# A change to a kernel

A Trainium2 kernel in Tile for eight cores. Each change is traced through the code before it is run; then its result is given, and at the end why.

## The inputs

From the reference program:

~~~python
kernel_name = 'mk_cond_seq_d2_seqx_r4_ef5251'
~~~

The reference program's inputs, by name, type and shape, before any split over the cores:

~~~text
x: bfloat16 [64, 64, 256]
cond_1024: bfloat16 [64, 256]
L0_cond_W_qkv: bfloat16 [256, 768]
L0_cond_b_qkv: bfloat16 [768]
L0_cond_W_proj: bfloat16 [256, 256]
L0_cond_b_proj: bfloat16 [256]
L0_cond_W_fc1: bfloat16 [256, 1024]
L0_cond_b_fc1: bfloat16 [1024]
L0_cond_W_fc2: bfloat16 [1024, 256]
L0_cond_b_fc2: bfloat16 [256]
L0_cond_W_ada: bfloat16 [256, 1536]
L0_cond_b_ada: bfloat16 [1536]
L1_cond_w_proj: bfloat16 [512, 256]
L1_cond_b_proj: bfloat16 [512]
L1_cond_rms_weight: bfloat16 [256]
~~~

## The kernel

This version passes the check below.

~~~python
import concourse.tile as tile
from concourse import mybir
BF = mybir.dt.bfloat16
F32 = mybir.dt.float32
U32 = mybir.dt.uint32
ALU = mybir.AluOpType
ACT = mybir.ActivationFunctionType
AX = mybir.AxisListType
NT = 4
MAGIC = 12582912.0
def input_shard_spec():
    dp = ("core_a", "core_b", "hbm")
    return {"x": (dp, None, None), "cond_1024": (dp, None)}
def kernel(tc: tile.TileContext, ins: dict, outs: list) -> None:
    nc = tc.nc
    V, S, T, G = nc.vector, nc.scalar, nc.tensor, nc.gpsimd
    out = outs[0]
    ET = mybir.EngineType
    with tc.sbuf_pool(name="const", bufs=1) as cp, tc.sbuf_pool(name="work", bufs=3) as wp, tc.psum_pool(
        name="ps", bufs=4
    ) as pp, tc.psum_pool(name="psl", bufs=1) as pl:
        def ps(shape, dt=F32):
            return pp.tile(shape, dt, name="s")
        every = [cp.tile([128, 8, 256], BF, name=f"every{t}") for t in range(NT)]
        with tc.collective(
            replica_groups=[list(range(8))], shared_outs=[e[:] for e in every], sems=NT
        ) as cc, tc.manual_schedule(engines={ET.PE, ET.Activation, ET.DVE, ET.Pool, ET.SP}):
            c_sb = cp.tile([8, 256], BF, name="c_sb")
            nc.sync.dma_start(out=c_sb[:], in_=ins["cond_1024"][:, :])
            w_ada = cp.tile([128, 2, 1536], BF, name="w_ada")
            ada_in = ins["L0_cond_W_ada"][:, :].rearrange("(k p) f -> p k f", p=128)
            nc.sync.dma_start(out=w_ada[:, :, 0:512], in_=ada_in[:, :, 0:512])
            x_sb = cp.tile([128, NT, 256], BF, name="x_sb")
            xin = ins["x"][:, :, :].rearrange("(t b) n f -> (b n) t f", b=2)
            nc.sync.dma_start(out=x_sb[:, 0:2, :], in_=xin[:, 0:2, :])
            def load_w(name, cols, kt, eng=nc.sync):
                w = cp.tile([128, kt, cols], BF, name="w_" + name)
                eng.dma_start(out=w[:], in_=ins[name][:, :].rearrange("(k p) f -> p k f", p=128))
                return w
            def load_row(name, n, eng):
                r = cp.tile([1, n], BF, name="r_" + name)
                eng.dma_start(out=r[:], in_=ins[name][:].unsqueeze(0))
                return r
            r_ada = load_row("L0_cond_b_ada", 1536, nc.scalar)
            r_qkv = load_row("L0_cond_b_qkv", 768, nc.scalar)
            w_qkv = load_w("L0_cond_W_qkv", 768, 2)
            nc.sync.dma_start(out=x_sb[:, 2:4, :], in_=xin[:, 2:4, :])
            nc.sync.dma_start(out=w_ada[:, :, 512:1536], in_=ada_in[:, :, 512:1536])
            w_pr = load_w("L0_cond_W_proj", 256, 2)
            w_l1 = load_w("L1_cond_w_proj", 256, 4)
            w_f1 = load_w("L0_cond_W_fc1", 1024, 2)
            w_f2 = load_w("L0_cond_W_fc2", 256, 8)
            ident = cp.tile([128, 128], BF, name="ident")
            V.memset(ident[:], 1.0)
            G.affine_select(
                out=ident[:], in_=ident[:], pattern=[[-1, 128]], base=0, channel_multiplier=1,
                compare_op=ALU.is_equal, fill=0.0,
            )
            busy = cp.tile([128, 512], BF, name="busy")
            V.memset(busy[:].bitcast(U32), 0)
            def keep_warm(n, cols=512):
                p = ps([128, 512])
                for _ in range(n):
                    T.matmul(p[:, 0:cols], busy[:, 0:128], busy[:, 0:cols], start=True, stop=True)
            ones = cp.tile([1, 8], BF, name="ones")
            V.memset(ones[:], 1.0)
            twos = cp.tile([1, 8], BF, name="twos")
            V.memset(twos[:], 2.0)
            mhalf = cp.tile([128, 4], F32, name="mhalf")
            V.memset(mhalf[:], -0.5)
            ones32 = cp.tile([128, 128], F32, name="ones32")
            V.memset(ones32[:], 1.0)
            keep_warm(8)
            nm = [cp.tile([128, 128], BF, name=f"nm{i}") for i in range(2)]
            for n in nm:
                V.memset(n[:].bitcast(U32), 0)
            pb = cp.tile([128, 256], BF, name="pb")
            b1 = cp.tile([128, 1024], BF, name="b1")
            b2 = cp.tile([128, 256], BF, name="b2")
            V.memset(b1[:].bitcast(U32), 0)
            sel = cp.tile([128, 8, 64], BF, name="sel")
            for r in range(2):
                rr = slice(64 * r, 64 * r + 64)
                G.tensor_copy(sel[rr, :, :], ident[rr, 64 * r : 64 * r + 8].unsqueeze(2).to_broadcast([64, 8, 64]))
            vbf = cp.tile([128, NT * 544], BF, name="vbk")
            vbk = vbf[:].rearrange("p (t b j a d) -> p t b j a d", t=NT, b=2, j=8, a=2, d=17)
            G.memset(vbf[:].bitcast(U32), 0)
            for par in range(2):
                G.memset(vbk[64 * par : 64 * par + 64, :, :, :, par, 16:17].rearrange("p t b j o -> p (t b j) o"), 1.0)
            mv1 = cp.tile([128, NT, 2], F32, name="mv1")
            rs1 = cp.tile([128, NT], F32, name="rs1")
            def ln1_stats(ts):
                for t in ts:
                    st = wp.tile([128, 6], F32, name="st")
                    V.bn_stats(st[:], x_sb[:, t, :])
                    V.bn_aggr(mv1[:, t, :], st[:])
                a, b = ts[0], ts[-1] + 1
                ve = wp.tile([128, NT], F32, name="ve1")
                V.tensor_scalar(ve[:, a:b], mv1[:, a:b, 1], 1e-6, None, op0=ALU.add)
                G.tensor_tensor(rs1[:, a:b], ve[:, a:b], mhalf[:, a:b], op=ALU.pow)
            gate = cp.tile([128, NT, 2, 256], BF, name="gate")
            ab = cp.tile([128, NT, 2, 256], BF, name="ab")
            def token_rows(dst, rows):
                for t in range(NT):
                    for b in range(2):
                        i = 2 * t + b
                        nc.sync.dma_start(
                            out=dst[64 * b : 64 * b + 64, t, :, :].rearrange("p g f -> p (g f)"),
                            in_=rows[i : i + 1, :, :].rearrange("p g f -> p (g f)").unsqueeze(1).to_broadcast([1, 64, 512]),
                        )
            K = {}
            def bias_T(p, row, two, ms):
                for i, m in enumerate(ms):
                    T.matmul(
                        p[:, i, :], row[:, 128 * m : 128 * m + 128], two[:], start=(i == 0), stop=False,
                        skip_group_check=True,
                    )
            def main_T(p, w, rhs, ms):
                for i, m in enumerate(ms):
                    for k in range(2):
                        T.matmul(
                            p[:, i, :], w[:, k, 128 * m : 128 * m + 128], rhs[:, k, :], start=False, stop=(k == 1),
                            skip_group_check=True,
                        )
            def setup():
                th = cp.tile([8, 256], F32, name="th")
                S.activation(th[:], c_sb[:], ACT.Tanh, scale=0.5)
                sil = cp.tile([8, 256], BF, name="sil")
                V.scalar_tensor_tensor(sil[:], th[:], 1.0, c_sb[:], op0=ALU.add, op1=ALU.mult)
                mask = cp.tile([128, 4], F32, name="mask")
                V.tensor_reduce(
                    mask[:], ident[:].rearrange("p (r v i) -> p v r i", r=2, v=4), axis=AX.XY, op=ALU.add
                )
                K["mask"] = mask
                pa = ps([128, 4, 8])
                bias_T(pa, r_ada, twos, [2, 3, 0, 1])
                p = ps([128, 2, 8], BF)
                for k in range(2):
                    T.transpose(p[:, k, :], sil[:, 128 * k : 128 * k + 128], ident[0:8, 0:8])
                silT = cp.tile([128, 2, 8], BF, name="silT")
                S.copy(silT[:], p[:])
                ln1_stats([0, 1])
                main_T(pa, w_ada, silT, [2, 3, 0, 1])
                s1p = cp.tile([128, 2, 8], F32, name="s1p")
                V.tensor_scalar(s1p[:], pa[:, 0:2, :], 0.5, 1.0, op0=ALU.mult, op1=ALU.add)
                sh1 = cp.tile([128, 2, 8], BF, name="sh1")
                V.tensor_scalar(sh1[:], pa[:, 2:4, :], 0.5, None, op0=ALU.mult)
                K["s1p"] = s1p
                yield
                p = ps([128, 4, 8])
                bias_T(p, r_qkv, ones, [0, 1, 4, 5])
                main_T(p, w_qkv, sh1, [0, 1, 4, 5])
                qb = cp.tile([128, 2, 8], F32, name="qb")
                V.tensor_copy(qb[:], p[:, 0:2, :])
                vb = cp.tile([128, 2, 8], BF, name="vb")
                V.tensor_copy(vb[:], p[:, 2:4, :])
                K["qb"] = qb
                ln1_stats([2, 3])
                r_pr = load_row("L0_cond_b_proj", 256, nc.scalar)
                r_f1 = load_row("L0_cond_b_fc1", 1024, nc.scalar)
                G.memset(pb[:].bitcast(U32), 0)
                G.memset(b2[:].bitcast(U32), 0)
                G.dma_start(out=b2[0:8, :], in_=ins["L0_cond_b_fc2"][:].partition_broadcast(8))
                bl1 = cp.tile([8, 512], BF, name="bl1")
                G.dma_start(out=bl1[:], in_=ins["L1_cond_b_proj"][:].partition_broadcast(8))
                rms8 = cp.tile([8, 256], BF, name="rms8")
                G.dma_start(out=rms8[:], in_=ins["L1_cond_rms_weight"][:].partition_broadcast(8))
                yield
                grow = cp.tile([8, 2, 256], BF, name="grow")
                p = ps([8, 2, 256])
                for i, c0 in enumerate([512, 1280]):
                    T.matmul(
                        p[:, i, :], twos[:], r_ada[:, c0 : c0 + 256], start=(i == 0), stop=False, skip_group_check=True
                    )
                for i, c0 in enumerate([512, 1280]):
                    for k in range(2):
                        T.matmul(
                            p[:, i, :], silT[:, k, :], w_ada[:, k, c0 : c0 + 256], start=False, stop=(k == 1),
                            skip_group_check=True,
                        )
                S.activation(grow[:], p[:], ACT.Copy, scale=0.5)
                token_rows(gate, grow)
                wabs = cp.tile([128, 1], F32, name="wabs")
                wjunk = cp.tile([128, 1024], BF, name="wjunk")
                S.activation(wjunk[:], w_l1[:].rearrange("p m k -> p (m k)"), ACT.Abs, accum_out=wabs[:])
                yield
                p = ps([8, 256])
                T.matmul(p[:], ones[:], r_pr[:], start=True, stop=False)
                for k in range(2):
                    T.matmul(p[:], vb[:, k, :], w_pr[:, k, :], start=False, stop=(k == 1))
                V.tensor_copy(pb[0:8, :], p[:])
                yield
                p = ps([128, 4, 8])
                bias_T(p, r_ada, twos, [6, 7, 8, 9])
                main_T(p, w_ada, silT, [6, 7, 8, 9])
                s2p = cp.tile([128, 2, 8], F32, name="s2p")
                V.tensor_scalar(s2p[:], p[:, 2:4, :], 0.5, 1.0, op0=ALU.mult, op1=ALU.add)
                sh2 = cp.tile([128, 2, 8], BF, name="sh2")
                V.tensor_scalar(sh2[:], p[:, 0:2, :], 0.5, None, op0=ALU.mult)
                K["s2p"] = s2p
                p = ps([128, 1])
                T.matmul(p[:], ones32[:], wabs[:], start=True, stop=True)
                wmean = cp.tile([128, 1], F32, name="wmean")
                V.tensor_scalar(wmean[:], p[:], 1.0 / 131072.0, 1e-5, op0=ALU.mult, op1=ALU.max)
                wsc = cp.tile([128, 1], F32, name="wsc")
                V.reciprocal(wsc[:], wmean[:])
                wr = cp.tile([128, 1024], F32, name="wr")
                wq = cp.tile([128, 4, 256], BF, name="wq")
                G.tensor_scalar(wr[:], w_l1[:].rearrange("p m k -> p (m k)"), wsc[:], MAGIC, op0=ALU.mult, op1=ALU.add)
                yield
                for h in range(2):
                    f = slice(512 * h, 512 * h + 512)
                    p = ps([8, 512])
                    T.matmul(p[:], ones[:], r_f1[:, f], start=True, stop=False)
                    for k in range(2):
                        T.matmul(p[:], sh2[:, k, :], w_f1[:, k, f], start=False, stop=(k == 1))
                    S.copy(b1[0:8, f], p[:])
                    if h == 0:
                        G.tensor_scalar(wr[:], wr[:], MAGIC, 1.0, op0=ALU.subtract, op1=ALU.min)
                        yield
                G.tensor_scalar(wq[:].rearrange("p m k -> p (m k)"), wr[:], -1.0, None, op0=ALU.max)
                cmx = cp.tile([8, 1], F32, name="cmx")
                V.tensor_reduce(cmx[:], c_sb[:], axis=AX.X, op=ALU.max, apply_absolute_value=True)
                cinv = cp.tile([8, 1], F32, name="cinv")
                V.tensor_scalar(cinv[:], cmx[:], 1e-5, 1.0 / 127.0, op0=ALU.max, op1=ALU.mult)
                csc = cp.tile([8, 1], F32, name="csc")
                V.reciprocal(csc[:], cinv[:])
                fac = cp.tile([8, 1], F32, name="fac")
                V.tensor_tensor(fac[:], cinv[:], wmean[0:8, :], op=ALU.mult)
                cr = cp.tile([8, 256], F32, name="cr")
                G.tensor_scalar(cr[:], c_sb[:], csc[:], MAGIC, op0=ALU.mult, op1=ALU.add)
                G.tensor_scalar(cr[:], cr[:], MAGIC, 127.0, op0=ALU.subtract, op1=ALU.min)
                cq = cp.tile([8, 256], BF, name="cq")
                G.tensor_scalar(cq[:], cr[:], -128.0, None, op0=ALU.max)
                yield
                wqT = cp.tile([128, 2, 512], BF, name="wqT")
                for k in range(2):
                    p = ps([128, 512], BF)
                    for m in range(4):
                        T.transpose(p[:, 128 * m : 128 * m + 128], wq[:, m, 128 * k : 128 * k + 128], ident[:])
                    S.copy(wqT[:, k, :], p[:])
                p = ps([128, 2, 8], BF)
                for k in range(2):
                    T.transpose(p[:, k, :], cq[:, 128 * k : 128 * k + 128], ident[0:8, 0:8])
                cqT = cp.tile([128, 2, 8], BF, name="cqT")
                V.tensor_copy(cqT[:], p[:])
                yield
                p = ps([8, 512])
                for k in range(2):
                    T.matmul(p[:], cqT[:, k, :], wqT[:, k, :], start=(k == 0), stop=(k == 1))
                emb = cp.tile([8, 512], F32, name="emb")
                V.scalar_tensor_tensor(emb[:], p[:], fac[:], bl1[:], op0=ALU.mult, op1=ALU.add)
                arow = cp.tile([8, 2, 256], BF, name="arow")
                G.tensor_scalar(emb[:, 0:256], emb[:, 0:256], 1.0, None, op0=ALU.add)
                G.tensor_tensor(arow[:, 0, :], emb[:, 0:256], rms8[:], op=ALU.mult)
                G.tensor_copy(arow[:, 1, :], emb[:, 256:512])
                token_rows(ab, arow)
                yield
            def transpose256(z):
                p = ps([128, 2, 128], BF)
                for k in range(2):
                    T.transpose(p[:, k, :], z[:, 128 * k : 128 * k + 128], ident[:])
                return p
            def modT(z, sc, t):
                p = transpose256(z)
                h = wp.tile([128, 2, 128], BF, name="hT")
                V.tensor_tensor(
                    h[:].rearrange("p k (b n) -> p k b n", b=2),
                    p[:].rearrange("p k (b n) -> p k b n", b=2),
                    sc[:, :, 2 * t : 2 * t + 2].unsqueeze(3).to_broadcast([128, 2, 2, 64]),
                    op=ALU.mult,
                )
                return h
            of = out[:, :, :].rearrange("(r t b) n f -> t (b n) r f", r=8, b=2)
            def ln1_z(t):
                z = cp.tile([128, 256], BF, name=f"z{t}")
                zeng = V if t == 0 else G
                zeng.tensor_scalar(
                    z[:], x_sb[:, t, :], mv1[:, t, 0:1], rs1[:, t : t + 1], op0=ALU.subtract, op1=ALU.mult
                )
                return z
            def run_tile(t):
                hT = modT(zs[t], K["s1p"], t)
                yield
                pq = ps([128, 4, 128])
                for m in range(4):
                    for k in range(2):
                        T.matmul(
                            pq[:, m, :], w_qkv[:, k, 128 * m : 128 * m + 128], hT[:, k, :],
                            start=(k == 0), stop=(k == 1),
                        )
                qT = wp.tile([128, 2, 128], BF, name="qT")
                V.tensor_tensor(
                    qT[:].rearrange("p m (b n) -> p m b n", b=2),
                    pq[:, 0:2, :].rearrange("p m (b n) -> p m b n", b=2),
                    K["qb"][:, :, 2 * t : 2 * t + 2].unsqueeze(3).to_broadcast([128, 2, 2, 64]),
                    op=ALU.add,
                )
                kv = wp.tile([128, 2, 2, 4, 64], BF, name="kv")
                for v in range(4):
                    S.activation(
                        kv[:, :, :, v, :].rearrange("p m b n -> p (m b) n"),
                        pq[:, 2:4, :].rearrange("p m (b n) -> p (m b) n", n=64), ACT.Copy,
                        scale=K["mask"][:, v : v + 1],
                    )
                pv = ps([128, 2, 8, 16])
                for b in range(2):
                    for k in range(2):
                        for par in range(2):
                            wv = w_qkv[:, k, 512:768].rearrange("p (j a d) -> p j a d", a=2, d=16)[:, :, par, :]
                            T.matmul(
                                pv[64 * par : 64 * par + 64, b, :, :], hT[:, k, 64 * b : 64 * b + 64], wv,
                                start=(k == 0), stop=(k == 1),
                            )
                for par in range(2):
                    pr = slice(64 * par, 64 * par + 64)
                    S.copy(vbk[pr, t, :, :, par, 0:16], pv[pr, :, :, :])
                yield
                A = pl.tile([128, 2, 512], F32, name="A")
                for mt in range(2):
                    for r in range(2):
                        for b in range(2):
                            rr = slice(64 * r, 64 * r + 64)
                            tb = slice(64 * b, 64 * b + 64)
                            T.matmul(
                                A[tb, r, 256 * mt : 256 * mt + 256], qT[rr, mt, tb],
                                kv[rr, mt, b, :, :].rearrange("p v n -> p (v n)"),
                                start=(mt == 0), stop=(mt == 1), skip_group_check=True,
                            )
                n = nm[t % 2]
                with nc.allow_low_precision("the row maximum rounded to bf16"):
                    V.tensor_reduce(
                        n[:].rearrange("p (r c) -> p r c", r=2)[:, :, 0:8],
                        A[:].rearrange("p r (h m) -> p r h m", m=64), axis=AX.X, op=ALU.max, negate=True,
                    )
                B = pl.tile([128, 2, 4, 128], F32, name="B")
                for mt in range(2):
                    for vp in range(2):
                        for b in range(2):
                            for r in range(2):
                                rr = slice(64 * r, 64 * r + 64)
                                tb = slice(64 * b, 64 * b + 64)
                                T.matmul(
                                    B[:, r, 2 * mt + vp, tb],
                                    kv[rr, mt, b, 2 * vp : 2 * vp + 2, :].rearrange("p v n -> p (v n)"), qT[rr, mt, tb],
                                    start=(mt + vp + b == 0), stop=False, skip_group_check=True,
                                )
                yield
                pn = ps([128, 128], BF)
                T.transpose(pn[:], n[:], ident[:])
                nmT = wp.tile([128, 128], BF, name="nmT")
                V.tensor_copy(nmT[:], pn[:])
                yield
                for c in range(4):
                    for r in range(2):
                        rr = slice(64 * r, 64 * r + 64)
                        T.matmul(
                            B[:, r, c, :], sel[rr, 2 * c : 2 * c + 2, :].rearrange("p v n -> p (v n)"), nmT[rr, :],
                            start=False, stop=(c == 3), skip_group_check=True,
                        )
                E = wp.tile([128, 8, 128], BF, name="E")
                S.activation(
                    E[:].rearrange("p c n -> p (c n)"), B[:].rearrange("p r c n -> p (r c n)"), ACT.Exp, scale=0.25
                )
                yield
                po = ps([128, 8, 2, 17])
                for j in range(8):
                    mt, r, vp = j // 4, (j // 2) % 2, j % 2
                    c = 4 * r + 2 * mt + vp
                    for b in range(2):
                        tb = slice(64 * b, 64 * b + 64)
                        T.matmul(po[tb, j, :, :], E[:, c, tb], vbk[:, t, b, j, :, :], start=True, stop=True)
                rec = wp.tile([128, 8, 2], F32, name="rec")
                V.reciprocal(rec[:], po[:, :, :, 16])
                o = wp.tile([128, 256], BF, name="o")
                V.tensor_tensor(
                    o[:].rearrange("p (j a d) -> p j a d", a=2, d=16), po[:, :, :, 0:16],
                    rec[:].unsqueeze(3).to_broadcast([128, 8, 2, 16]), op=ALU.mult,
                )
                yield
                p = transpose256(o)
                oT = wp.tile([128, 2, 128], BF, name="oT")
                S.copy(oT[:], p[:])
                yield
                tok = sel[:, 2 * t : 2 * t + 2, :].rearrange("p b n -> p (b n)")
                p = ps([128, 256])
                T.matmul(p[:], tok, pb[:], start=True, stop=False)
                for k in range(2):
                    T.matmul(p[:], oT[:, k, :], w_pr[:, k, :], start=False, stop=(k == 1))
                x2 = wp.tile([128, 256], BF, name="x2", bufs=4)
                gp = wp.tile([128, 256], BF, name="gp")
                V.tensor_tensor(gp[:], p[:], gate[:, t, 0, :], op=ALU.mult)
                G.tensor_tensor(x2[:], gp[:], x_sb[:, t, :], op=ALU.add)
                yield
                st = wp.tile([128, 6], F32, name="st")
                V.bn_stats(st[:], x2[:])
                mv = wp.tile([128, 2], F32, name="mv")
                V.bn_aggr(mv[:], st[:])
                ve = wp.tile([128, 2], F32, name="ve")
                V.tensor_scalar(ve[:, 0:1], mv[:, 1:2], 1e-6, None, op0=ALU.add)
                G.tensor_tensor(ve[:, 1:2], ve[:, 0:1], mhalf[:, 0:1], op=ALU.pow)
                yield
                z = wp.tile([128, 256], BF, name="z2")
                V.tensor_scalar(z[:], x2[:], mv[:, 0:1], ve[:, 1:2], op0=ALU.subtract, op1=ALU.mult)
                hT = modT(z, K["s2p"], t)
                yield
                g = wp.tile([128, 8, 128], BF, name="g")
                p = pl.tile([128, 8, 128], F32, name="A" if t % 2 == 0 else "B")
                for h in range(2):
                    for m in range(4 * h, 4 * h + 4):
                        f = slice(128 * m, 128 * m + 128)
                        T.matmul(p[:, m, :], b1[:, f], tok, start=True, stop=False)
                        for k in range(2):
                            T.matmul(p[:, m, :], w_f1[:, k, f], hT[:, k, :], start=False, stop=(k == 1))
                    hs = slice(4 * h, 4 * h + 4)
                    S.activation(g[:, hs, :], p[:, hs, :], ACT.Gelu_apprx_tanh)
                yield
                p = ps([128, 256])
                T.matmul(p[:], tok, b2[:], start=True, stop=False)
                for m in range(8):
                    T.matmul(p[:], g[:, m, :], w_f2[:, m, :], start=False, stop=(m == 7))
                gp = wp.tile([128, 256], BF, name="gp2")
                V.tensor_tensor(gp[:], p[:], gate[:, t, 1, :], op=ALU.mult)
                x3 = wp.tile([128, 256], BF, name="x3")
                V.tensor_tensor(x3[:], gp[:], x2[:], op=ALU.add)
                sq = wp.tile([128, 256], BF, name="sq")
                ms = wp.tile([128, 3], F32, name="ms")
                S.activation(sq[:], x3[:], ACT.Square, scale=1.0 / 16.0, accum_out=ms[:, 0:1])
                yield
                xa = wp.tile([128, 256], BF, name="xa")
                V.tensor_tensor(xa[:], x3[:], ab[:, t, 0, :], op=ALU.mult)
                V.tensor_scalar(ms[:, 1:2], ms[:, 0:1], 1e-6, None, op0=ALU.add)
                G.tensor_tensor(ms[:, 2:3], ms[:, 1:2], mhalf[:, 0:1], op=ALU.pow)
                yield
                mine = wp.tile([128, 256], BF, name="mine", bufs=4)
                V.scalar_tensor_tensor(mine[:], xa[:], ms[:, 2:3], ab[:, t, 1, :], op0=ALU.mult, op1=ALU.add)
                inc = cc.remote_dma_broadcast_einops(
                    every[t][:], mine[:], remote_sem=cc.sems[t], repeat="R p f -> S p R f"
                )
                cc.wait_inc(cc.sems[t], inc, acquire=[every[t][:]])
                nc.sync.dma_start(out=of[t], in_=every[t][:])
                yield
            st = setup()
            next(st)
            zs = [ln1_z(0)]
            gens = [run_tile(t) for t in range(NT)]
            next(gens[0])
            next(st)
            zs += [ln1_z(t) for t in (1, 2, 3)]
            for k in range(1, 20):
                for t in (range(NT) if k != 10 else reversed(range(NT))):
                    if 0 <= k - 2 * t < 14:
                        next(gens[t])
                next(st, None)
~~~

## The check

Each version is built for the chip and then run in the instruction-level simulator with its race detector on. The run must end, and the outputs must be finite and agree with the reference within bounds. A version can fail by a data race, a semaphore race, a deadlock, NaN or inf, wrong values, a read of memory that it has not written, or a refusal by the build. The simulator fills memory that was never written with NaN and refuses most reads of bytes that still belong to an earlier tile. Tile gives a tile its slot at its first write; tiles of one tag take their slots in the order in which the code first writes them, while other ready work may be reordered; a deadlock over slots is found when the kernel is built.

## Change 1, to the kernel above

~~~diff
--- before.py
+++ after.py
@@ -139,7 +139,7 @@
                     T.transpose(p[:, k, :], sil[:, 128 * k : 128 * k + 128], ident[0:8, 0:8])
                 silT = cp.tile([128, 2, 8], BF, name="silT")
                 S.copy(silT[:], p[:])
-                ln1_stats([0, 1])
+                ln1_stats([0])
                 main_T(pa, w_ada, silT, [2, 3, 0, 1])
                 s1p = cp.tile([128, 2, 8], F32, name="s1p")
                 V.tensor_scalar(s1p[:], pa[:, 0:2, :], 0.5, 1.0, op0=ALU.mult, op1=ALU.add)
@@ -155,7 +155,6 @@
                 vb = cp.tile([128, 2, 8], BF, name="vb")
                 V.tensor_copy(vb[:], p[:, 2:4, :])
                 K["qb"] = qb
-                ln1_stats([2, 3])
                 r_pr = load_row("L0_cond_b_proj", 256, nc.scalar)
                 r_f1 = load_row("L0_cond_b_fc1", 1024, nc.scalar)
                 G.memset(pb[:].bitcast(U32), 0)
@@ -274,7 +273,7 @@
             of = out[:, :, :].rearrange("(r t b) n f -> t (b n) r f", r=8, b=2)
             def ln1_z(t):
                 z = cp.tile([128, 256], BF, name=f"z{t}")
-                zeng = V if t == 0 else G
+                zeng = V if t < 2 else G
                 zeng.tensor_scalar(
                     z[:], x_sb[:, t, :], mv1[:, t, 0:1], rs1[:, t : t + 1], op0=ALU.subtract, op1=ALU.mult
                 )
@@ -282,17 +281,19 @@
             def run_tile(t):
                 hT = modT(zs[t], K["s1p"], t)
                 yield
-                pq = ps([128, 4, 128])
-                for m in range(4):
-                    for k in range(2):
-                        T.matmul(
-                            pq[:, m, :], w_qkv[:, k, 128 * m : 128 * m + 128], hT[:, k, :],
-                            start=(k == 0), stop=(k == 1),
-                        )
+                pk = ps([128, 2, 128])
+                pq = ps([128, 2, 128])
+                for dst, c0 in ((pk, 256), (pq, 0)):
+                    for m in range(2):
+                        for k in range(2):
+                            T.matmul(
+                                dst[:, m, :], w_qkv[:, k, c0 + 128 * m : c0 + 128 * m + 128], hT[:, k, :],
+                                start=(k == 0), stop=(k == 1),
+                            )
                 qT = wp.tile([128, 2, 128], BF, name="qT")
                 V.tensor_tensor(
                     qT[:].rearrange("p m (b n) -> p m b n", b=2),
-                    pq[:, 0:2, :].rearrange("p m (b n) -> p m b n", b=2),
+                    pq[:].rearrange("p m (b n) -> p m b n", b=2),
                     K["qb"][:, :, 2 * t : 2 * t + 2].unsqueeze(3).to_broadcast([128, 2, 2, 64]),
                     op=ALU.add,
                 )
@@ -300,7 +301,7 @@
                 for v in range(4):
                     S.activation(
                         kv[:, :, :, v, :].rearrange("p m b n -> p (m b) n"),
-                        pq[:, 2:4, :].rearrange("p m (b n) -> p (m b) n", n=64), ACT.Copy,
+                        pk[:].rearrange("p m (b n) -> p (m b) n", n=64), ACT.Copy,
                         scale=K["mask"][:, v : v + 1],
                     )
                 pv = ps([128, 2, 8, 16])
@@ -446,9 +447,12 @@
             gens = [run_tile(t) for t in range(NT)]
             next(gens[0])
             next(st)
+            next(gens[0])
+            ln1_stats([1, 2, 3])
             zs += [ln1_z(t) for t in (1, 2, 3)]
-            for k in range(1, 20):
-                for t in (range(NT) if k != 10 else reversed(range(NT))):
+            next(st)
+            for k in range(2, 20):
+                for t in (range(NT) if k < 10 else reversed(range(NT))):
                     if 0 <= k - 2 * t < 14:
                         next(gens[t])
                 next(st, None)
~~~

### Trace

1. The diff, hunk by hunk.
- `setup`, first stage: `ln1_stats([0, 1])` becomes `ln1_stats([0])`. It touches `mv1`, `rs1`, tags `st` and `ve1`.
- `setup`, second stage: `ln1_stats([2, 3])` is removed. Same buffers.
- `ln1_z`: `zeng` is V for t = 0 and 1, not only for t = 0. It touches `z1`.
- `run_tile`, second stage: `pq` [128,4,128] is split into `pk` and `pq`, both [128,2,128], PSUM tag `s`; k columns are computed first. The qT read and the four kv reads move to the new names.
- Driver: `next(gens[0])`, `ln1_stats([1, 2, 3])`, the z tiles and `next(st)` are written out; the loop starts at k = 2 and is reversed for every k >= 10.

2. Statistics: who writes `mv1` and `rs1` before each read? `ln1_stats([0])` gives a = 0, b = 1, so `mv1[:, 0, :]`, `ve[:, 0:1]` and `rs1[:, 0:1]` are written before `zs = [ln1_z(0)]`. The late call gives a = 1, b = 4: three `bn_stats`/`bn_aggr` pairs write rows 1, 2, 3, then `ve[:, 1:4]` from `mv1[:, 1:4, 1]`, then `rs1[:, 1:4]` by a GpSimd pow. `zs += [ln1_z(t) for t in (1, 2, 3)]` stands on the next line. All four columns are written first. `mhalf[:, 1:4]` lies inside its four columns.

3. Do the `st` and `ve1` slots suffice? `st` has 3 slots; each tile is read by the `bn_aggr` on the following line. Four early tiles and four later ones never overlap by more than their own pair. `ve1` now has two tiles instead of two before ([0, 1] and [2, 3]), each read by the following pow. No slot is held across a yield.

4. Inputs of the moved statistics: `x_sb[:, 2:4, :]` comes from the second `xin` DMA, issued in the prologue, and the tile framework makes the Vector read wait for it. The removed second-stage block carried no explicit wait; its results had no reader before the z tiles.

5. Is the z1 instruction legal on VectorE? It reads `x_sb[:, 1, :]` bf16 in SBUF with two [128,1] fp32 pointer scalars, `mv1[:, 1, 0:1]` and `rs1[:, 1:2]`. The Trainium skill's VectorE page requires two [P,1] scalars to share a dtype; both are F32. All start at partition 0, so the quadrant condition of that page does not arise. The pow on GpSimd feeding a VectorE scalar is a cross-engine dependency through `rs1`, which is a tracked tile.

6. The split matmul. For `(pk, 256)`: m = 0 reads columns 256:384, m = 1 reads 384:512. The old m = 2, 3 read 256:384 and 384:512. For `(pq, 0)`: 0:128 and 128:256, the old m = 0, 1. So `pk` holds the old `pq[:, 2:4, :]`, and `pq` the old `pq[:, 0:2, :]`. `pk[:].rearrange("p m (b n) -> p (m b) n", n=64)` has shape [128,4,64], matching `kv[:, :, :, v, :]` merged to [128,4,64]. `pq[:]` becomes [128,2,2,64], matching qT and `qb`.

7. Accumulation bits inside a bank: could the `start=True` of m = 1 damage m = 0? The Trainium skill's PSUM page says the first-matmul flag clears bits over the bank and quadrants, not data. The m = 0 pair (k = 0, 1) has finished before m = 1 starts, and nothing adds to it later. Each tile is 2 x 128 x 4 = 1024 bytes, padded to one bank. The values stand.

8. Bank conflict: VectorE reads `pq` and ScalarE reads `pk`, now in different banks, since two live tiles do not share one. PE then writes `pv` in a third.

9. Does tag `s` with 4 slots run out? Banks: 4 for `s`, 2 for `A` (2 x 512 x 4 = 4 KiB), 2 for `B`, total 8. In the second stage `pk`, `pq` and `pv` are live together, three tiles; all reads (qT, kv, vbk copies) are written before the yield. Earlier `setup` tiles have their readers written in their own stages. A matmul taking a fifth slot waits only for readers already issued earlier in the code. No cycle forms.

10. Driver order, first trips. `next(st)` gives stage 1 and K["s1p"]; `next(gens[0])` is call 0; `next(st)` sets K["qb"]; the added `next(gens[0])` is call 1, which needs `qb`, `mask` and `vbk`, all written. Then statistics, z1 to z3, and the third `next(st)`. Formerly k = 1 did call 1 of tile 0 and then the third setup stage. At k = 2 the new loop does call 2 of tile 0 and call 0 of tile 1, whose `zs[1]` exists; the fourth setup stage follows. No call is lost: tile 0 has used calls 0 and 1, and k = 2..13 gives calls 2..13. Tile 3 gets k = 6..19.

11. Reversal and the single-slot `B`: is B of one tile written while an older one awaits its reader? Tile t first writes B at k = 2 + 2t and finishes it at k = 4 + 2t. At k = 4, 6, 8 the order is ascending, so call 4 of the old tile precedes call 2 of the new one. Reversal there would hold the slot, but `k < 10` excludes these. At k = 10 only tile 3 finishes B (call 4), and no call 2 remains.

12. Later uses: call 10 falls at k = 10 (A), 12 (B), 14 (A), 16 (B). A of tile 3 was read at k = 8 and B at k = 10; the gelus at k = 10 and 12 read their tiles in the same call. Reversal finds no open tile of these tags.

13. Work tags at k >= 10. At k = 13 the order is tile 3 call 7, tile 2 call 9, tile 1 call 11, tile 0 call 13. `ms` spans calls 11 to 13: tile 1 opens one while tile 0's is open, two of 3 slots. `x2` spans calls 7 to 11: at k = 13 tiles 1, 2, 3 are open, three of 4. `hT`, `g`, `xa`, `o`, `oT`, `E` live one step; tiles are two steps apart, so at most one or two coexist.

14. Remote sends: call 13 falls at k = 13, 15, 17, 19, one tile each, so `cc.sems[t]` and `every[t]` keep the order 0, 1, 2, 3 on every core. Reversal merely places the send after the other tiles' steps of that k. Each semaphore still has its one increment and wait.

15. Setup products against readers: `pb` at the end of k = 2, read at call 7, k >= 7; `s2p` at k = 3, read at k >= 9; `b1` by k = 5, read at k >= 10; `ab` at k = 7, read at k >= 12. All precede.

16. Weighing: no fault was found. The riskiest access is the reuse of single-slot `B`, closed by `range(NT) if k < 10`, with the last call 2 at k = 8. The forecast is that the version passes.

Verdict before the run: it passes the check (chance of passing: 94 in 100).

### Result

The version passed the check.

## Why change 1 passed

A near version deadlocked:

~~~text
concourse.bass_interp.DeadlockException: Deadlock detected!
Tile B_421 (needed by I-422, InstMatmult from kernel.py::343) is waiting for a slot of tag 'B' (without tag= or offset=, a tile's tag is its name) of pool 'psl' (bufs=1); all of that tag's slots are held by B_327.
If the tiles on a line above must be live at the same time, raise bufs= for their tag or give some of them another tag.
Core 0, ins I-423, InstMatmult from kernel.py::343 deadlocked waiting for instruction I-422, InstMatmult from kernel.py::343 to start in instruction I-423
[cut]
~~~

From that version to this one (the hunks that bear on the fault; 5 others are left out):

~~~diff
--- before.py
+++ after.py
@@ -447,7 +448,10 @@
             next(gens[0])
             next(st)
+            next(gens[0])
+            ln1_stats([1, 2, 3])
             zs += [ln1_z(t) for t in (1, 2, 3)]
-            for k in range(1, 20):
-                for t in reversed(range(NT)):
+            next(st)
+            for k in range(2, 20):
+                for t in (range(NT) if k < 10 else reversed(range(NT))):
                     if 0 <= k - 2 * t < 14:
                         next(gens[t])
~~~

The easiest place to break was the single slot of tag `B` (`psl`, `bufs=1`). A tile first writes its B scores in its call 2 and adds `nmT` in its call 4, where the `Exp` reads them. With `k - 2 * t`, tile 1 makes call 2 at k = 4, the trip where tile 0 makes call 4; tiles 1/2 and 2/3 repeat this at k = 6 and 8.

The line `for t in (range(NT) if k < 10 else reversed(range(NT))):` runs the older tile first on those trips, so its last matmuls and its `Exp` precede the newer tile's first B write. Reversal starts at k = 10, when only tile 3 still has B open and no call 2 remains; tile 0's `Gelu_apprx_tanh` tile takes `A` then.

The near version had `for t in reversed(range(NT))` on every trip. Its message says that `B_421`, needed by the matmul I-422, waits for the slot held by `B_327`. Likely `B_327` is tile 0's and `B_421` tile 1's at k = 4: the matmuls that let tile 0 release B are written after I-422 on the same engine. The rule, one slot under code-order first writes with PE's order fixed by `tc.manual_schedule`, comes from the code, the stated slot rules and the message. Tile finds such a deadlock while building, so no program reaches a chip.

The trace in hindsight. The forecast was right. Step 11 decided it: it traced B to k = 4, 6 and 8 and said that reversal there would hold the slot, which the near version shows.

Step 12's "Reversal finds no open tile of these tags" is false: tile 3's B is open from k = 8 until its call 4 at k = 10. That call comes first in the reversed trip, and the gelu tile of that trip uses `A`.

Step 14's "Each semaphore still has its one increment and wait" is false: a repeat broadcast is a push in which all eight senders add, 16 in all or 32 for a Shared destination.

The pass settles the slot counts of steps 9 and 13 and, for the simulator only, the sends.

To carry over. When a change reorders the calls of interleaved tile generators, list for each single-slot tag the trip of its first write and the trip of its last read, and check that the older tile's last use is written before the newer tile's first write.
